# A change to a kernel

A Trainium2 kernel in raw Bass. Each change is traced through the code before it is run; then its result is given, and at the end why.

## The inputs

From the reference program:

~~~python
kernel_name = 'mk_seq_postln_d2_jaxref_r8_aa3fa8'
~~~

The reference program's inputs, by name, type and shape:

~~~text
L0_attn_x: float32 [4, 512, 128]
L0_attn_W_dkv: float32 [128, 32]
L0_attn_W_uk: float32 [32, 512]
L0_attn_W_uv: float32 [32, 512]
L0_attn_W_dq: float32 [128, 64]
L0_attn_W_uq: float32 [64, 512]
L0_attn_W_qr: float32 [64, 256]
L0_attn_W_kr: float32 [128, 32]
L0_attn_W_out: float32 [512, 128]
L0_attn_idx_wq: float32 [128, 256]
L0_attn_idx_wk: float32 [128, 64]
L0_attn_idx_w: float32 [4]
L0_attn_raw_delta: float32 [16]
L0_ffn_input_ids: int32 [2, 64]
L0_ffn_gate_w: float32 [16, 128]
L0_ffn_gate_b: float32 [16]
L0_ffn_w13: float32 [16, 128, 128]
L0_ffn_w2: float32 [16, 128, 64]
L0_ffn_w13_s: float32 [128, 128]
L0_ffn_w2_s: float32 [128, 64]
L1_attn_in_proj_w: float32 [512, 128]
L1_attn_conv_w: float32 [256, 1, 4]
L1_attn_conv_b: float32 [256]
L1_attn_x_proj_w: float32 [40, 256]
L1_attn_dt_proj_w: float32 [256, 8]
L1_attn_dt_proj_b: float32 [256]
L1_attn_A_log: float32 [256, 16]
L1_attn_D: float32 [256]
L1_attn_out_proj_w: float32 [128, 256]
L1_ffn_wg: float32 [128, 8]
L1_ffn_W: float32 [8, 128, 128]
L1_ffn_b: float32 [8, 128]
~~~

## The kernel

This version passes the check below. Parts that the changes do not touch are left out, as marked.

~~~python
from contextlib import ExitStack, contextmanager
import numpy as np
import concourse.bass as bass
from concourse import mybir
F32 = mybir.dt.float32
F16 = mybir.dt.float16
BF16 = mybir.dt.bfloat16
U32 = mybir.dt.uint32
ALU = mybir.AluOpType
ACT = mybir.ActivationFunctionType
AX = mybir.AxisListType
B, L, D = 4, 512, 128
P = 128
NT = L // P
# ... lines 15 to 23 left out
NE, INTER, TOP_E = 16, 64, 4
ROUTE = 2.5
DI, DS, DCONV, DTR = 256, 16, 4, 8
NE2 = 8
# ... lines 28 to 30 left out
ROWS_AHEAD = 4
LOG1P = (2.000000007877749, 0.6666631593507906, 0.4002485372356232, 0.2796141883332212, 0.28174657270344106)
class Signal:
    def __init__(self, sem, per, unit=1, first=0):
        self.sem, self.per, self.unit, self.first, self.k = sem, per, unit, first, 0
    def up(self):
        self.k = self.k % self.per + 1
        return self.unit
    def now(self, b):
        return self.at(b, self.k)
    def at(self, b, k):
        row, ahead = b if isinstance(b, tuple) else (b, 0)
        return row * (self.per * self.unit) + (self.first + k + ahead * self.per) * self.unit
# ... lines 44 to 49 left out
def build(nc, x, w128, w64, consts, setup_c, out, at128, at64, atc, ats):
    with ExitStack() as ctx:
        def sb(name, shape, dt=F32):
            return ctx.enter_context(nc.sbuf_tensor(name, shape, dt))
        def semaphore(name):
            return ctx.enter_context(nc.semaphore(name))
        def signal(name, per, unit=1, first=0):
            s = Signal(semaphore(name), per, unit, first)
            signals[name] = s
            return s
        signals = {}
        bank = [ctx.enter_context(nc.psum_tensor(f"bank{n}", [P, 512], F32)) for n in range(8)]
# ... lines 62 to 75 left out
        def w(name):
            return piece(W, at128, name)
# ... lines 78 to 94 left out
        one = sb("one", [P, 1])
        two = sb("two", [P, 1])
        eps = sb("eps", [P, 1])
        floor = sb("floor", [P, 1])
# ... lines 99 to 106 left out
        table = sb("table", [P, NT, 64])
        tparts = sb("tparts", [P, NT, 3, 64], BF16)
# ... lines 109 to 111 left out
        tres = score[:, :, :].rearrange("p a c -> p (a c)")[:, 0:512].rearrange("p (s n c) -> p s n c", s=2, n=NT)
# ... lines 113 to 158 left out
        XRT = sb("XRT", [P, L])
        Y2 = sb("Y2", [P, NT, D])
# ... lines 161 to 164 left out
        CB = big[:, :, :, :].rearrange("p k j t -> p (k j) t")
        SG = sb("SG", [P, 2, L])
        HT = sb("HT", [P, L])
        rt = HT[:, 0:6 * NT * NE].rearrange("p (k n e) -> p k n e", k=6, n=NT)
        req = SG[:, 1, 0:NT * NE * TOP_E].rearrange("p (n e k) -> p n e k", n=NT, e=NE)
        XP = sb("XP", [P, 2, L + DCONV - 1])
        SZ = sb("SZ", [P, 2, L])
        CV = sb("CV", [P, 2, L])
        U = sb("U", [P, 2, L])
        XD = sb("XD", [DTR + 2 * DS, L])
        CT = XD[0:NE, :]
# ... lines 176 to 179 left out
        ez, eu = big[:, 0, :, :], big[:, 1, :, :]
# ... lines 181 to 189 left out
        keep = sb("keep", [P, NT, NE2])
        gate = sb("gate", [P, NT, NE2])
        csum = sb("csum", [P, NE2])
# ... lines 193 to 198 stand in the diff
        idx_rows = nc.dram_tensor("idx_rows", [2, P * NREM], F16, kind="Internal").ap()
        comb_rows = nc.dram_tensor("comb_rows", [NE, L], F32, kind="Internal").ap()
        bc_rows = nc.dram_tensor("bc_rows", [2 * DS, L], F32, kind="Internal").ap()
# ... lines 202 to 206 left out
        hold_dve, hold_pe = semaphore("hold_vector"), semaphore("hold_tensor")
# ... lines 208 to 213 left out
        vec = signal("vector_step", PER["vec"])
        vec2 = signal("vector_step_rest", PER["vec2"])
        vec_k = signal("vector_step_keys", PER["vec_k"])
        act_s = signal("scalar_step", PER["act"])
        act_k = signal("scalar_step_keys", PER["act_k"])
        act2 = signal("scalar_step_rest", PER["act2"])
# ... lines 220 to 224 left out
        kr_sp = signal("kr_logs_ready", 1)
# ... lines 226 to 231 stand in the diff
        ix_used = signal("index_relu_used", 4 * NT)
# ... lines 233 to 280 left out
        comb_ok = signal("comb_ready", 1)
        ct_ps = signal("comb_t_in_psum", 1)
        ct_sb = signal("comb_t_in_sbuf", 1)
        ct_st = signal("comb_stored", 1, 16)
# ... lines 285 to 304 stand in the diff
        xd_sb = signal("xdbl_in_sbuf", 1)
# ... lines 306 to 325 left out
        gT_sb = signal("gates_t_in_sbuf", 1)
        bias_ps = signal("bias_in_psum", 1)
# ... lines 328 to 353 stand in the diff
            with fori(1, B - 1) as b:
# ... lines 355 to 361 left out
        def _(sp):
            def load(b):
                sp.dma_start(X[:, :, :], x[b].rearrange("(n p) d -> p n d", p=P)).then_inc(x_in.sem, x_in.up())
            def keys(b):
                for _ in range(KEY_PHASES):
                    yield
            def tiles(b, last=False):
                if not last:
                    sp.wait_ge(x_copied.sem, x_copied.at(b, 1))
                    sp.sem_inc(hold_sp, 1)
                    load(b + 1)
                for i in range(NT):
                    for _ in range(3):
                        yield
                    sp.wait_ge(idx_ok.sem, idx_ok.at(b, i + 1))
                    sp.dma_start(idx_rows[i % 2].rearrange("(q j) -> q j", j=NREM), idxh[:, :]).then_inc(idx_st.sem, idx_st.up())
                    sp.wait_ge(idx_st.sem, idx_st.at(b, i + 1))
                    of_chunk = idx_rows[i % 2].rearrange("(b c x) -> c b x", b=4, c=4)
                    for c in range(4):
                        sp.dma_start(ib[:, c, :].rearrange("p (b x) -> p b x", b=4),
                                     of_chunk[c].unsqueeze(0).to_broadcast([P, 4, 2 * P])).then_inc(ib_in[c].sem, ib_in[c].up())
                    for _ in range(TILE_PHASES - 4):
                        yield
                    if i == 0:
                        sp.wait_ge(attn_done.sem, attn_done.at(b, 0))
                    sp.wait_ge(psum_ok.sem, psum_ok.at(b, i + 1))
                    sp.wait_ge(ro_sb.sem, ro_sb.at(b, i + 1))
                    to = scr[i % 2].rearrange("(b x a) (h e) -> a b h x e", b=4, a=4, h=NH)
                    for a in range(4):
                        for bb in range(4):
                            p0 = 32 * a + 8 * bb
                            sp.dma_start(to[a, bb], RO[p0:p0 + 8, :, :]).then_inc(ro_st.sem, ro_st.up())
                    sp.wait_ge(ro_st.sem, ro_st.at(b, 16 * (i + 1)))
                    if i >= 1:
                        sp.wait_ge(on_ok.sem, on_ok.at(b, i))
                    sp.dma_start(RB[:, :, :].rearrange("p h e -> p (h e)"), scr[i % 2]).then_inc(rb_in.sem, rb_in.up())
                    yield
            def merges(b):
                for _ in range(MERGE_PHASES):
# ... lines 401 to 407 stand in the diff
                sp.wait_ge(ct_st.sem, ct_st.at(b, 1))
# ... lines 409 to 425 stand in the diff
                    for k in range(2):
                        src = bc_rows[k * DS + n:k * DS + n + 1, :].to_broadcast([P, L])
                        row_in = (b_in, c_in)[k][n % ROWS_AHEAD]
# ... lines 429 to 435 stand in the diff
# ... lines 436 to 448 left out
        def _(pe):
            mm = pe.matmul
            def turn(o, i_, k=P):
                return pe.transpose(o, i_, ident[0:k, 0:k])
# ... lines 453 to 464 left out
            def keys(b):
# ... lines 466 to 481 left out
                for i in range(NT):
                    mm(bank[0][:, i * 64:(i + 1) * 64], XT[:, i * P:(i + 1) * P], w("kv"), start=True, stop=True)
                for i in range(1, NT):
# ... lines 485 to 490 stand in the diff
                pe.sem_inc(hold_pe, 1)
                for i in range(NT):
                    m = turn(bank[1][:, i * P:(i + 1) * P], KD[:, i, :, :].rearrange("p a c -> p (a c)"))
                m.then_inc(kt_ps.sem, kt_ps.up())
                yield
            def tiles(b):
                for i in range(NT):
# ... lines 498 to 651 left out
# ... lines 652 to 657 stand in the diff
# ... lines 658 to 668 left out
            def rest(b, alone=False):
# ... lines 670 to 673 left out
                for i in range(NT):
# ... lines 675 to 714 stand in the diff
                yield
                pe.wait_ge(rT_sb.sem, rT_sb.at(b, 2))
                for k in range(2):
                    mm(bank[5 + k][:, :], w("inp")[:, k * P:(k + 1) * P], XRT[:, :], start=True, stop=True).then_inc(xz_ps.sem, xz_ps.up())
                yield
# ... lines 720 to 728 stand in the diff
                    m = mm(bank[7][0:40, :], w("xp")[:, j, :], U[:, j, :], start=(j == 0), stop=(j == 1))
# ... lines 730 to 733 left out
# ... lines 734 to 742 stand in the diff
# ... lines 743 to 750 left out
                for i in range(NT):
                    for j in range(2):
                        m = mm(bank[7][:, i * P:(i + 1) * P], YG[:, j, i * P:(i + 1) * P], w("op")[:, j, :],
# ... lines 754 to 765 stand in the diff
                    o = bank[7][:, 64 + i * NE2:64 + (i + 1) * NE2]
                    mm(o, tri_bf[:, :], mk_bf[:, i, :], start=True, stop=False)
# ... lines 768 to 772 left out
# ... lines 773 to 779 stand in the diff
                pe.sem_inc(hold_pe, 1)
# ... lines 781 to 793 stand in the diff
            for h in range(NH):
                m = mm(bank[0][0:64, h * DC:(h + 1) * DC], wh("uqT")[:, h, :], wh("ukT")[:, h, :],
# ... lines 796 to 805 left out
        def _(act):
# ... lines 807 to 813 left out
            def keys(b):
                act.wait_ge(xt_ps.sem, xt_ps.at(b, 1))
                A(XT[:, :], bank[0][:, :], ACT.Copy).then_inc(xt_sb.sem, xt_sb.up())
                yield
                for k, dst in enumerate((KI[:, :], QI[:, 0, :], QI[:, 1, :], CQ[:, :])):
                    act.wait_ge(proj_ps.sem, proj_ps.at(b, k + 1))
                    src = bank[1][0:64, :] if k == 3 else bank[1 + k][:, :]
                    A(dst, src, ACT.Copy).then_inc(proj_sb.sem, proj_sb.up())
                act.wait_ge(kv_ps.sem, kv_ps.at(b, 1))
# ... lines 823 to 828 stand in the diff
            def tiles(b):
                for i in range(NT):
# ... lines 831 to 929 left out
# ... lines 930 to 935 stand in the diff
                act.wait_ge(oT_ps.sem, oT_ps.at(b, NT))
                A(OT[:, :, :].rearrange("p a c -> p (a c)"), bank[4][:, 256:512], ACT.Copy).then_inc(oT_sb.sem, oT_sb.up())
                yield
            def norm_scale(b, k):
                act.wait_ge(var_ok.sem, var_ok.at(b, k))
                A(lnv[:, :], mv[:, :, 1], ACT.Ln, bias=eps[:, :]).then_inc(act2.sem, act2.up())
                act.wait_ge(act2.sem, act2.at(b, act2.k))
                A(rstd[:, :], lnv[:, :], ACT.Exp, scale=-0.5).then_inc(rstd_ok.sem, rstd_ok.up())
# ... lines 944 to 981 stand in the diff
                yield
                act.wait_ge(rT_ps.sem, rT_ps.at(b, 2))
                A(XRT[:, :], bank[5][:, :], ACT.Copy).then_inc(rT_sb.sem, rT_sb.up())
                yield
                for k in range(2):
                    act.wait_ge(xz_ps.sem, xz_ps.at(b, k + 1))
                    A(XP[:, k, DCONV - 1:], bank[5 + k][:, :], ACT.Copy).then_inc(xz_sb.sem, xz_sb.up())
# ... lines 989 to 1010 stand in the diff
                act.wait_ge(act2.sem, act2.now(b))
                A(dt_b, dt_a, ACT.Exp, scale=-1.0).then_inc(act2.sem, act2.up())
                act.wait_ge(act2.sem, act2.now(b))
# ... lines 1014 to 1019 stand in the diff
                for n in range(DS):
                    for j in range(2):
                        if n >= 2:
                            act.wait_ge(scan_ok.sem, scan_ok.at(b, n - 1))
                        decay = bank[2 * (n % 2) + j][:, :] if alone else dA[:, n % 2, j, :]
# ... lines 1025 to 1032 stand in the diff
                A(XRT[:, :], bank[5][:, :], ACT.Copy).then_inc(rT_sb.sem, rT_sb.up())
                yield
                act.wait_ge(pm_ok.sem, pm_ok.at(b, 1))
                A(pr[:, 1, :, :], pr[:, 0, :, :], ACT.Exp).then_inc(pe_ok.sem, pe_ok.up())
# ... lines 1037 to 1048 stand in the diff
            A(Aneg[:, :, :].rearrange("p a c -> p (a c)"), w("alog").rearrange("p a c -> p (a c)"),
              ACT.Exp).then_inc(s_seta, 1)
# ... lines 1051 to 1063 left out
        def _(pool):
            def keys(b):
                for _ in range(KEY_PHASES):
                    yield
            def tiles(b):
                pool.wait_ge(attn_done.sem, attn_done.at(b, 0))
                pool.wait_ge(x_in.sem, x_in.at(b, 1))
                pool.wait_ge(xt_ps.sem, xt_ps.at(b, 1))
                pool.sem_inc(hold_pool, 1)
                pool.tensor_copy(Y1[:, :, :], X[:, :, :]).then_inc(x_copied.sem, x_copied.up())
                for _ in range(NT * TILE_PHASES):
                    yield
            def merges(b):
                for _ in range(MERGE_PHASES):
                    yield
            def close(b):
# ... lines 1080 to 1096 stand in the diff
                        pool.wait_ge(del_ok.sem, del_ok.at(b, 1))
                        row_in = b_in[n % ROWS_AHEAD]
                        pool.wait_ge(row_in.sem, row_in.at(b, n // ROWS_AHEAD + 1))
# ... lines 1100 to 1108 left out
            rows_loop(keys, tiles, merges, close, rest, pool.Fori)
        @block.vector
# ... lines 1111 to 1116 stand in the diff
                    dve.wait_ge(ol_ps.sem, ol_ps.at(b[0], 2 * NT))
# ... lines 1118 to 1132 left out
                m.then_inc(vec_k.sem, vec_k.up())
                dve.wait_ge(vec_k.sem, vec_k.now(b))
                for k in range(2):
# ... lines 1136 to 1152 stand in the diff
                dve.wait_ge(vec.sem, vec.now(b))
                TT(dm[:, 0, :], ml[:, :], mj[:, :], ALU.subtract)
# ... lines 1155 to 1178 left out
            def tiles(b):
# ... lines 1180 to 1202 left out
                def top8(t, r):
# ... lines 1204 to 1213 left out
                    dve.wait_ge(vec.sem, vec.now(b))
                for i in range(NT):
# ... lines 1216 to 1221 stand in the diff
                    top8(i, 2)
# ... lines 1223 to 1304 left out
                    if i < NT - 1:
# ... lines 1306 to 1311 stand in the diff
                yield
            def norm_sums(b, Y):
                dve.sem_inc(hold_dve, 1)
                for i in range(NT):
                    m = dve.bn_stats(stats[:, i, :], Y[:, i, :])
                m.then_inc(vec2.sem, vec2.up())
                dve.wait_ge(vec2.sem, vec2.at(b, vec2.k))
                dve.sem_inc(hold_dve, 1)
                for i in range(NT):
                    m = dve.bn_aggr(mv[:, i, :], stats[:, i, :])
                m.then_inc(var_ok.sem, var_ok.up())
                dve.wait_ge(var_ok.sem, var_ok.at(b, var_ok.k))
# ... lines 1324 to 1329 left out
            def close(b):
# ... lines 1331 to 1334 left out
                norm_sums(b, Y1)
                dve.wait_ge(rest_done.sem, rest_done.at(b, 0))
# ... lines 1337 to 1342 stand in the diff
                dve.wait_ge(vec2.sem, vec2.now(b))
                dve.reciprocal(rt[:, 2, :, :], rt[:, 1, :, :]).then_inc(vec2.sem, vec2.up())
# ... lines 1345 to 1351 stand in the diff
                m.then_inc(vec2.sem, vec2.up())
# ... lines 1353 to 1373 left out
                STT(out=rt[:, 5, :, :], in0=rt[:, 4, :, :], scalar=ROUTE,
# ... lines 1375 to 1395 stand in the diff
                norm_sums(b, Y2)
# ... lines 1397 to 1401 left out
                for j in range(2):
# ... lines 1403 to 1406 left out
                    for k in range(1, DCONV):
                        done = cv_ok if k == DCONV - 1 else vec2
                        STT(out=CV[:, j, :], in0=XP[:, j, k:k + L], scalar=cw[:, k:k + 1], in1=CV[:, j, :],
                                 op0=ALU.mult, op1=ALU.add).then_inc(done.sem, done.up())
# ... lines 1411 to 1425 stand in the diff
                for j in range(2):
# ... lines 1427 to 1433 stand in the diff
                m.then_inc(dtx_ok.sem, dtx_ok.up())
# ... lines 1435 to 1444 left out
# ... lines 1445 to 1450 stand in the diff
                dve.wait_ge(vec2.sem, vec2.now(b))
                TT(DU[:, :, :], DEL[:, :, :], U[:, :, :], ALU.mult).then_inc(del_ok.sem, del_ok.up())
# ... lines 1453 to 1490 left out
# ... lines 1491 to 1496 stand in the diff
                norm_sums(b, Y2)
# ... lines 1498 to 1543 left out
# ... lines 1544 to 1549 stand in the diff
                dve.wait_ge(vec2.sem, vec2.now(b))
                for i in range(NT):
                    for k in range(2):
# ... lines 1553 to 1564 stand in the diff
# ... lines 1565 to 1618 left out
            dve.sem_inc(attn_done.sem, 1)
            dve.sem_inc(rest_done.sem, 1)
# ... lines 1621 to 1631 stand in the diff
        a = np.asarray(a)
        where[name] = (off, a.shape[0], a.shape[1:])
# ... lines 1634 to 1673 left out
    rows = lambda v: np.broadcast_to(v[None, :], (P, v.shape[0]))
# ... lines 1675 to 1706 left out
~~~

## The check

Each version is built for the chip and then run in the instruction-level simulator with its race detector on. The run must end, and the outputs must be finite and agree with the reference within bounds. A version can fail by a data race, a semaphore race, a deadlock, NaN or inf, wrong values, a read of memory that it has not written, or a refusal by the build. The simulator fills memory that was never written with NaN and refuses most reads of bytes that still belong to an earlier tile.

## Change 1, to the kernel above

~~~diff
--- before.py
+++ after.py
@@ -193,6 +193,7 @@
         SG_turn = (SG, G[:, :, :].rearrange("p (k n) c -> p k (n c)", k=2),
                    GT[:, 0, :, :].rearrange("p (k n) c -> p k (n c)", k=2))
         HT_turn = (HT[:, :], KI[:, :], XT[:, :])
+        GU_turn = (U[:, 0, :], U[:, 1, :], SZ[:, 0, :])
         GTs = CT[0:NE2, :]
         OUT = CV[:, :, :].rearrange("p j t -> p (j t)")[:, 0:NT * D].rearrange("p (n d) -> p n d", n=NT)
         scr = nc.dram_tensor("rows_bounce", [2, P, NH * 34], F32, kind="Internal").ap()
@@ -226,6 +227,7 @@
         kv_in = signal("kv_dup_ready", 1)
         kt_ps = signal("kt_in_psum", 1)
         kt_sb = signal("kt_in_sbuf", 1)
+        parts_k = signal("table_parts_step", 4)
         parts_ok = signal("table_parts_ready", 1)
         ix_ps = signal("index_scores_in_psum", 4 * NT)
         ix_relu = signal("index_relu_ready", 4 * NT)
@@ -285,20 +287,18 @@
         cb_sb = signal("comb_spread", 2, 16)
         ga_ps = signal("gate_in_psum", 9)
         up_ps = signal("up_in_psum", 9)
-        ga_used = signal("gate_used", 9)
+        gm_ok = signal("gate_clamped", 9)
+        gx_ok = signal("gate_in_sbuf", 9)
+        ga_used = signal("gate_times_up_ready", 9)
         sg_ok = signal("gate_sigmoid_ready", 9)
         hu_ok = signal("hidden_ready", 9)
-        ht_ok = signal("hidden_scaled", 8)
+        ht_ok = signal("gate_times_up_scaled", 8)
         y_part = signal("expert_out_part", 9)
         xz_ps = signal("xz_in_psum", 4)
         xz_sb = signal("xz_in_sbuf", 2)
-        zl_ok = signal("z_logs_ready", 2)
-        zm_ok = signal("z_log_sigmoid_ready", 2)
         ze_ok = signal("z_sigmoid_ready", 2)
         sz_ok = signal("z_gate_ready", 2)
         cv_ok = signal("conv_ready", 2)
-        ul_ok = signal("u_logs_ready", 2)
-        um_ok = signal("u_log_sigmoid_ready", 2)
         ue_ok = signal("u_sigmoid_ready", 2)
         u_ok = signal("u_ready", 2)
         xd_ps = signal("xdbl_in_psum", 1)
@@ -328,26 +328,35 @@
         e_ps = signal("top1_out_in_psum", 2 * NT)
         e_used = signal("top1_out_used", 2 * NT)
         def weave(first, second):
+            step = 0
             live = [first, second]
             while live:
                 for g in list(live):
-                    if next(g, "end") == "end":
-                        live.remove(g)
+                    for _ in range(2 if g is second and step in TWICE else 1):
+                        if g in live and next(g, "end") == "end":
+                            live.remove(g)
+                step += 1
         def both(first, second):
             while True:
                 ended = [next(g, "end") == "end" for g in (first, second)]
                 if all(ended):
                     return
                 yield
-        def turn_of(alone, p):
-            return p % 3 if alone else 0
+        def turns(alone):
+            return 3 if alone else 1
         first_bank = (5, 0, 2)
         def row_after(b):
             return (b, 1)
         def rows_loop(keys, tiles, merges, close, rest, fori):
             def attention(b, last=False):
-                yield from tiles(b)
-                yield from (merges(b) if last else both(merges(b), keys(row_after(b))))
+                tile_phases = tiles(b)
+                for _ in range(NT * TILE_PHASES - 1):
+                    next(tile_phases)
+                    yield
+                def row_end():
+                    yield from tile_phases
+                    yield from merges(b)
+                yield from (row_end() if last else both(row_end(), keys(row_after(b))))
             weave(keys(0), iter(()))
             weave(attention(0), iter(()))
             close(0)
@@ -401,7 +410,7 @@
                     yield
             def rest(b, alone=False):
                 sp.wait_ge(rest_done.sem, rest_done.at(b, 0))
-                for _ in range(ROUTE_PHASES - 1):
+                for _ in range(ROUTE_PHASES):
                     yield
                 sp.wait_ge(ct_sb.sem, ct_sb.at(b, 1))
                 sp.dma_start(comb_rows, CT[:, :]).then_inc(ct_st.sem, ct_st.up())
@@ -409,17 +418,15 @@
                 for e in range(2):
                     src = comb_rows.rearrange("(p e) t -> e p t", e=2)[e].unsqueeze(0).to_broadcast([64, NE // 2, L])
                     sp.dma_start(CB[64 * e:64 * e + 64, :, :], src).then_inc(cb_sb.sem, cb_sb.up())
-                yield
-                for _ in range(EXPERT_PHASES + NORM_PHASES + SCAN_IN_PHASES - 3):
+                for _ in range(EXPERT_PHASES - 2 + NORM_PHASES + SCAN_IN_PHASES - 4):
                     yield
                 sp.wait_ge(xd_sb.sem, xd_sb.at(b, 1))
                 sp.dma_start(bc_rows, XD[DTR:DTR + 2 * DS, :]).then_inc(xd_st.sem, xd_st.up())
                 sp.wait_ge(xd_st.sem, xd_st.at(b, 1))
                 for n in range(DS):
                     if n == ROWS_AHEAD:
-                        yield
-                        yield
-                        yield
+                        for _ in range(6):
+                            yield
                     if n >= ROWS_AHEAD:
                         sp.wait_ge(dBu_ok.sem, dBu_ok.at(b, n - ROWS_AHEAD + 1))
                         sp.wait_ge(hC_ok.sem, hC_ok.at(b, n - ROWS_AHEAD + 1))
@@ -429,7 +436,7 @@
                         sp.dma_start(BC[:, n % ROWS_AHEAD, k, :], src).then_inc(row_in.sem, row_in.up())
                     if n >= ROWS_AHEAD:
                         yield
-                for _ in range(ROWS_AHEAD + SCAN_OUT_PHASES + NORM_PHASES + TOP1_PHASES):
+                for _ in range(ROWS_AHEAD + SCAN_OUT_PHASES + NORM_PHASES + TOP1_PHASES - 1):
                     yield
                 sp.wait_ge(rest_done.sem, rest_done.at(b, 1))
                 sp.dma_start(out[b].rearrange("(n p) d -> p n d", p=P), OUT).then_inc(out_stored.sem, out_stored.up())
@@ -485,6 +492,7 @@
                     m = mm(bank[0][0:64, 256 + 32 * i:288 + 32 * i], XT[:, i * P - 64:i * P], w("kv")[:, 0:DC],
                            start=True, stop=True)
                 m.then_inc(kv_ps.sem, kv_ps.up())
+                yield
                 yield
                 pe.wait_ge(kv_in.sem, kv_in.at(b, 1))
                 pe.wait_ge(proj_sb.sem, proj_sb.at(b, 4))
@@ -652,6 +660,7 @@
                     yield
             def merges(b):
                 yield
+                yield
                 merge_turn(b, NT - 1)
                 merge_out(b, NT - 1)
                 yield
@@ -675,40 +684,39 @@
                     m = mm(bank[7][:, i * NE:(i + 1) * NE], XRT[:, i * P:(i + 1) * P], w("gate"), start=True, stop=True)
                 m.then_inc(rl_ps.sem, rl_ps.up())
                 yield
-                pe.wait_ge(comb_ok.sem, comb_ok.at(b, 1))
-                pe.sem_inc(hold_pe, 1)
-                for i in range(NT):
-                    m = turn(bank[7][0:NE, i * P:(i + 1) * P], rt[:, 5, i, :])
-                m.then_inc(ct_ps.sem, ct_ps.up())
-                yield
-                def second(p):
-                    free = ht_ok if p < 8 else hu_ok
-                    pe.wait_ge(free.sem, free.at(b, p + 1))
-                    kk = P if p < 8 else 64
-                    wt = w("w2")[:, p, :] if p < 8 else w("w2s")[0:64, :]
+                T, lag = turns(alone), 1 + alone
+                def second(k):
+                    pe.wait_ge(hu_ok.sem, hu_ok.at(b, k + 1))
+                    kk = P if k >= 1 else 64
+                    wt = w("w2")[:, k - 1, :] if k >= 1 else w("w2s")[0:64, :]
                     pe.sem_inc(hold_pe, 1)
                     for i in range(NT):
-                        m = mm(bank[7][:, i * P:(i + 1) * P], HT_turn[turn_of(alone, p)][0:kk, i * P:(i + 1) * P], wt,
-                               start=(p == 0 and i == 0), stop=(p == 8), skip_group_check=True)
+                        m = mm(bank[7][:, i * P:(i + 1) * P], HT_turn[k % T][0:kk, i * P:(i + 1) * P], wt,
+                               start=(k == 0 and i == 0), stop=(k == 8), skip_group_check=True)
                     m.then_inc(y_part.sem, y_part.up())
-                for p in range(9):
-                    pe.wait_ge(ct_sb.sem, ct_sb.at(b, 1))
-                    if p >= 1 + 2 * alone:
-                        pe.wait_ge(ga_used.sem, ga_used.at(b, p - 2 * alone))
-                    rows = P if p < 8 else 64
-                    k0 = first_bank[turn_of(alone, p)]
-                    wg = w("w1g")[:, p, :] if p < 8 else w("w1sg")
-                    wu = w("w1u")[:, p, :] if p < 8 else w("w1su")
+                for k in range(9):
+                    if k >= T:
+                        pe.wait_ge(ga_used.sem, ga_used.at(b, k - T + 1))
+                    rows = P if k >= 1 else 64
+                    k0 = first_bank[k % T]
+                    wg = w("w1g")[:, k - 1, :] if k >= 1 else w("w1sg")
+                    wu = w("w1u")[:, k - 1, :] if k >= 1 else w("w1su")
                     mm(bank[k0][0:rows, :], wg, XRT[:, :], start=True, stop=True).then_inc(ga_ps.sem, ga_ps.up())
-                    if p >= 1 + 2 * alone:
-                        pe.wait_ge(hu_ok.sem, hu_ok.at(b, p - 2 * alone))
                     mm(bank[k0 + 1][0:rows, :], wu, XRT[:, :], start=True, stop=True).then_inc(up_ps.sem, up_ps.up())
                     yield
-                    if p >= 1 + alone:
-                        second(p - 1 - alone)
-                    yield
-                for p in range(8 - alone, 9):
-                    second(p)
+                    if k == 0:
+                        pe.wait_ge(comb_ok.sem, comb_ok.at(b, 1))
+                        pe.sem_inc(hold_pe, 1)
+                        for i in range(NT):
+                            m = turn(bank[7][0:NE, i * P:(i + 1) * P], rt[:, 5, i, :])
+                        m.then_inc(ct_ps.sem, ct_ps.up())
+                    if k == lag:
+                        pe.wait_ge(ct_sb.sem, ct_sb.at(b, 1))
+                    if k >= lag:
+                        second(k - lag)
+                    yield
+                for k in range(9 - lag, 9):
+                    second(k)
                 yield
                 yield
                 turn_rows(b, 2)
@@ -720,9 +728,8 @@
                 for k in range(2, 4):
                     pe.wait_ge(xz_sb.sem, xz_sb.at(b, k - 1))
                     mm(bank[3 + k][:, :], w("inp")[:, k * P:(k + 1) * P], XRT[:, :], start=True, stop=True).then_inc(xz_ps.sem, xz_ps.up())
-                yield
-                yield
-                yield
+                for _ in range(3):
+                    yield
                 pe.wait_ge(u_ok.sem, u_ok.at(b, 2))
                 pe.sem_inc(hold_pe, 1)
                 for j in range(2):
@@ -734,9 +741,8 @@
                 pe.sem_inc(hold_pe, 1)
                 for j in range(2):
                     mm(bank[5 + j][:, :], w("dtw")[0:DTR, j * P:(j + 1) * P], XD[0:DTR, :], start=True, stop=True).then_inc(dt_ps.sem, dt_ps.up())
-                yield
-                yield
-                yield
+                for _ in range(5):
+                    yield
                 for n in range(DS + 1):
                     if n == 1:
                         pe.wait_ge(dtx_ok.sem, dtx_ok.at(b, 1))
@@ -754,12 +760,18 @@
                                start=(j == 0), stop=(j == 1))
                 m.then_inc(op_ps.sem, op_ps.up())
                 yield
+                yield
                 turn_rows(b, 3)
                 pe.wait_ge(rT_sb.sem, rT_sb.at(b, 3))
                 for i in range(NT):
                     m = mm(bank[7][:, i * NE2:(i + 1) * NE2], XRT[:, i * P:(i + 1) * P], w("wg"), start=True, stop=True)
                 m.then_inc(rl_ps.sem, rl_ps.up())
                 yield
+                def top1_out(i):
+                    for k in range(2):
+                        mm(bank[TOP1_BANKS[i][k]][:, :], XRT[:, i * P:(i + 1) * P], w("ew")[:, k * 512:(k + 1) * 512],
+                           start=True, stop=True).then_inc(e_ps.sem, e_ps.up())
+                top1_out(0)
                 yield
                 pe.wait_ge(mk_ok.sem, mk_ok.at(b, 1))
                 for i in range(NT):
@@ -773,7 +785,7 @@
                 pe.wait_ge(gate_ok.sem, gate_ok.at(b, 1))
                 pe.sem_inc(hold_pe, 1)
                 for i in range(NT):
-                    m = turn(bank[5][0:NE2, i * P:(i + 1) * P], gate[:, i, :])
+                    m = turn(bank[7][0:NE2, i * P:(i + 1) * P], gate[:, i, :])
                 m.then_inc(gT_ps.sem, gT_ps.up())
                 yield
                 pe.wait_ge(gT_sb.sem, gT_sb.at(b, 1))
@@ -781,13 +793,19 @@
                 for i in range(NT):
                     m = mm(bank[7][:, i * P:(i + 1) * P], GTs[:, i * P:(i + 1) * P], w("eb")[0:NE2, :], start=True, stop=True)
                 m.then_inc(bias_ps.sem, bias_ps.up())
-                for i in range(NT):
-                    for k in range(2):
-                        if i >= 1:
-                            pe.wait_ge(e_used.sem, e_used.at(b, 2 * i + k - 1))
-                        mm(bank[5 + k][:, :], XRT[:, i * P:(i + 1) * P], w("ew")[:, k * 512:(k + 1) * 512],
-                                     start=True, stop=True).then_inc(e_ps.sem, e_ps.up())
-                    yield
+                yield
+                top1_out(1)
+                yield
+                pe.wait_ge(e_used.sem, e_used.at(b, 2))
+                pe.sem_inc(hold_pe, 1)
+                top1_out(2)
+                pe.wait_ge(e_used.sem, e_used.at(b, 4))
+                pe.sem_inc(hold_pe, 1)
+                yield
+                pe.wait_ge(e_used.sem, e_used.at(b, 5))
+                pe.sem_inc(hold_pe, 1)
+                top1_out(3)
+                yield
                 yield
                 yield
             pe.wait_ge(s_load, 64)
@@ -823,6 +841,7 @@
                 kr = bank[0][:, 0:256].rearrange("p (n c) -> p n c", n=NT)[:, :, 32:64]
                 softplus_logs(b, act_k, kr, [kr_e[:, s, :, :] for s in range(3)], kr_sp)
                 yield
+                yield
                 act.wait_ge(kt_ps.sem, kt_ps.at(b, 1))
                 A(KT[:, :], bank[1][:, :], ACT.Copy).then_inc(kt_sb.sem, kt_sb.up())
                 yield
@@ -930,6 +949,7 @@
                     A(RO[:, :, 0:DC], bank[1][:, 0:256].rearrange("p (x c) -> p x c", x=8), ACT.Copy).then_inc(ro_sb.sem, ro_sb.up())
                     yield
             def merges(b):
+                yield
                 act.wait_ge(dm_ok.sem, dm_ok.at(b, NT))
                 A(em[:, :, :], dm[:, :, :], ACT.Exp, scale=SCALE).then_inc(em_ok.sem, em_ok.up())
                 yield
@@ -944,38 +964,46 @@
             def close(b):
                 norm_scale(b, 1)
             def rest(b, alone=False):
-                def sigmoid_logs(src, dst, done):
-                    A(dst, src, ACT.Abs).then_inc(act2.sem, act2.up())
-                    act.wait_ge(act2.sem, act2.now(b))
-                    A(dst, dst, ACT.Exp, scale=-1.0).then_inc(act2.sem, act2.up())
-                    act.wait_ge(act2.sem, act2.now(b))
-                    A(dst, dst, ACT.Ln, bias=one[:, :][0:dst.shape[0], :]).then_inc(done.sem, done.up())
-                def sigmoid_of(src, dst):
+                def clamped(src, dst, done):
                     low = floor[:, :][0:dst.shape[0], :]
-                    A(dst, src, ACT.Relu, bias=low).then_inc(act2.sem, act2.up())
-                    act.wait_ge(act2.sem, act2.now(b))
+                    A(dst, src, ACT.Relu, bias=low).then_inc(done.sem, done.up())
+                def sigmoid_logs(dst):
+                    low = floor[:, :][0:dst.shape[0], :]
                     A(dst, dst, ACT.Exp, scale=-1.0, bias=low).then_inc(act2.sem, act2.up())
                     act.wait_ge(act2.sem, act2.now(b))
                     A(dst, dst, ACT.Ln, bias=one[:, :][0:dst.shape[0], :]).then_inc(act2.sem, act2.up())
                     act.wait_ge(act2.sem, act2.now(b))
+                def sigmoid(src, logs, dst, done):
+                    clamped(src, logs, act2)
+                    act.wait_ge(act2.sem, act2.now(b))
+                    sigmoid_logs(logs)
+                    A(dst, logs, ACT.Exp, scale=-1.0).then_inc(done.sem, done.up())
                 act.wait_ge(rest_done.sem, rest_done.at(b, 0))
                 act.wait_ge(rT_ps.sem, rT_ps.at(b, 1))
                 A(XRT[:, :], bank[5][:, :], ACT.Copy).then_inc(rT_sb.sem, rT_sb.up())
                 act.wait_ge(rl_ps.sem, rl_ps.at(b, 1))
                 A(rt[:, 0, :, :], bank[7][:, 0:NT * NE].rearrange("p (n e) -> p n e", n=NT), ACT.Exp, scale=-1.0).then_inc(rl_e.sem, rl_e.up())
                 yield
-                act.wait_ge(ct_ps.sem, ct_ps.at(b, 1))
-                A(CT[:, :], bank[7][0:NE, :], ACT.Copy).then_inc(ct_sb.sem, ct_sb.up())
-                yield
-                for p in range(9):
-                    rows = P if p < 8 else 64
-                    SGp, k0 = SG_turn[turn_of(alone, p)], first_bank[turn_of(alone, p)]
-                    act.wait_ge(ga_ps.sem, ga_ps.at(b, p + 1))
-                    sigmoid_of(bank[k0][0:rows, :], SGp[0:rows, 0, :])
-                    if p >= 1 + 2 * alone:
-                        act.wait_ge(ht_ok.sem, ht_ok.at(b, p - 2 * alone))
-                    A(SGp[0:rows, 1, :], SGp[0:rows, 0, :], ACT.Exp, scale=-1.0).then_inc(sg_ok.sem, sg_ok.up())
-                    yield
+                T = turns(alone)
+                for k in range(9):
+                    rows = P if k >= 1 else 64
+                    SGk, k0 = SG_turn[k % T], first_bank[k % T]
+                    act.wait_ge(ga_ps.sem, ga_ps.at(b, k + 1))
+                    clamped(bank[k0][0:rows, :], SGk[0:rows, 0, :], gm_ok)
+                    if k >= 3:
+                        act.wait_ge(hu_ok.sem, hu_ok.at(b, k - 2))
+                    A(GU_turn[k % 3][0:rows, :], bank[k0][0:rows, :], ACT.Copy).then_inc(gx_ok.sem, gx_ok.up())
+                    yield
+                    act.wait_ge(gm_ok.sem, gm_ok.at(b, k + 1))
+                    sigmoid_logs(SGk[0:rows, 0, :])
+                    if k == 0:
+                        act.wait_ge(comb_ok.sem, comb_ok.at(b, 1))
+                    if k >= T:
+                        act.wait_ge(hu_ok.sem, hu_ok.at(b, k - T + 1))
+                    A(SGk[0:rows, 1, :], SGk[0:rows, 0, :], ACT.Exp, scale=-1.0).then_inc(sg_ok.sem, sg_ok.up())
+                    if k == 0:
+                        act.wait_ge(ct_ps.sem, ct_ps.at(b, 1))
+                        A(CT[:, :], bank[7][0:NE, :], ACT.Copy).then_inc(ct_sb.sem, ct_sb.up())
                     yield
                 yield
                 norm_scale(b, 2)
@@ -989,22 +1017,16 @@
                 yield
                 for k in range(2):
                     act.wait_ge(xz_ps.sem, xz_ps.at(b, k + 3))
-                    sigmoid_logs(bank[5 + k][:, :], ez[:, k, :], zl_ok)
+                    sigmoid(bank[5 + k][:, :], ez[:, k, :], SZ[:, k, :], ze_ok)
                 yield
                 for j in range(2):
                     act.wait_ge(cv_ok.sem, cv_ok.at(b, j + 1))
-                    sigmoid_logs(CV[:, j, :], eu[:, j, :], ul_ok)
-                yield
-                for k in range(2):
-                    act.wait_ge(zm_ok.sem, zm_ok.at(b, k + 1))
-                    A(SZ[:, k, :], ez[:, k, :], ACT.Exp).then_inc(ze_ok.sem, ze_ok.up())
-                yield
-                for j in range(2):
-                    act.wait_ge(um_ok.sem, um_ok.at(b, j + 1))
-                    A(U[:, j, :], eu[:, j, :], ACT.Exp).then_inc(ue_ok.sem, ue_ok.up())
+                    sigmoid(CV[:, j, :], eu[:, j, :], U[:, j, :], ue_ok)
+                yield
                 yield
                 act.wait_ge(xd_ps.sem, xd_ps.at(b, 1))
                 A(XD[:, :], bank[7][0:40, :], ACT.Copy).then_inc(xd_sb.sem, xd_sb.up())
+                yield
                 yield
                 act.wait_ge(dtx_ok.sem, dtx_ok.at(b, 1))
                 A(dt_a, dt_x, ACT.Abs).then_inc(act2.sem, act2.up())
@@ -1014,6 +1036,7 @@
                 A(dt_c, dt_b, ACT.Ln, bias=two[:, :]).then_inc(act2.sem, act2.up())
                 act.wait_ge(act2.sem, act2.now(b))
                 A(dt_c, dt_c, ACT.Exp, scale=-1.0).then_inc(dt_sp.sem, dt_sp.up())
+                yield
                 yield
                 yield
                 act.wait_ge(del_ok.sem, del_ok.at(b, 1))
@@ -1025,8 +1048,8 @@
                         A(decay, DEL[:, j, :], ACT.Exp, scale=Aneg[:, j, n:n + 1]).then_inc(dA_ok.sem, dA_ok.up())
                     if n >= 1:
                         yield
-                yield
-                yield
+                for _ in range(4):
+                    yield
                 norm_scale(b, 3)
                 yield
                 act.wait_ge(rT_ps.sem, rT_ps.at(b, 3))
@@ -1037,12 +1060,13 @@
                 yield
                 yield
                 act.wait_ge(gT_ps.sem, gT_ps.at(b, 1))
-                A(GTs[:, :], bank[5][0:NE2, :], ACT.Copy).then_inc(gT_sb.sem, gT_sb.up())
-                yield
-                for i in range(NT):
-                    yield
-                norm_scale(b, 4)
-                yield
+                A(GTs[:, :], bank[7][0:NE2, :], ACT.Copy).then_inc(gT_sb.sem, gT_sb.up())
+                yield
+                yield
+                for i in range(NT):
+                    if i == NT - 1:
+                        norm_scale(b, 4)
+                    yield
                 yield
             act.wait_ge(s_load, 64)
             A(dl[:, 0, :], w("rawd"), ACT.Exp, scale=-1.0).then_inc(s_seta, 1)
@@ -1080,17 +1104,16 @@
                 pass
             def rest(b, alone=False):
                 pool.wait_ge(rest_done.sem, rest_done.at(b, 0))
-                for _ in range(ROUTE_PHASES + 1):
-                    yield
-                for p in range(8):
-                    pool.wait_ge(hu_ok.sem, hu_ok.at(b, p + 1))
-                    if p >= 1 + 2 * alone:
-                        pool.wait_ge(y_part.sem, y_part.at(b, p - 2 * alone))
+                for _ in range(ROUTE_PHASES + 2):
+                    yield
+                for k in range(1, 9):
+                    pool.wait_ge(ga_used.sem, ga_used.at(b, k + 1))
                     pool.wait_ge(cb_sb.sem, cb_sb.at(b, 2))
-                    pool.tensor_tensor(HT_turn[turn_of(alone, p)], SG_turn[turn_of(alone, p)][:, 1, :], CB[:, p, :], ALU.mult).then_inc(ht_ok.sem, ht_ok.up())
-                    yield
-                    yield
-                for _ in range(EXPERT_PHASES - 17 + NORM_PHASES + SCAN_IN_PHASES):
+                    GUk = GU_turn[k % 3]
+                    pool.tensor_tensor(GUk, GUk, CB[:, k - 1, :], ALU.mult).then_inc(ht_ok.sem, ht_ok.up())
+                    yield
+                    yield
+                for _ in range(EXPERT_PHASES - 18 + NORM_PHASES + SCAN_IN_PHASES):
                     yield
                 for n in range(DS):
                     if alone:
@@ -1111,6 +1134,7 @@
         def _(dve):
             TT, TS, STT, CP = dve.tensor_tensor, dve.tensor_scalar, dve.scalar_tensor_tensor, dve.tensor_copy
             def keys(b):
+                yield
                 yield
                 yield
                 if isinstance(b, tuple):
@@ -1136,17 +1160,19 @@
                     TT(KD[:, :, k, DC:DC + HALF], krot[:, 0, :, 0:HALF], krot[:, 1, :, HALF:DR], ALU.subtract)
                     m = TT(KD[:, :, k, DC + HALF:64], krot[:, 0, :, HALF:DR], krot[:, 1, :, 0:HALF], ALU.add)
                 m.then_inc(kv_in.sem, kv_in.up())
-                CP(tparts[:, :, 0, :], table[:, :, :]).then_inc(vec_k.sem, vec_k.up())
-                dve.wait_ge(vec_k.sem, vec_k.now(b))
-                TT(tres[:, 0, :, :], table[:, :, :], tparts[:, :, 0, :], ALU.subtract).then_inc(vec_k.sem, vec_k.up())
-                dve.wait_ge(vec_k.sem, vec_k.now(b))
-                CP(tparts[:, :, 1, :], tres[:, 0, :, :]).then_inc(vec_k.sem, vec_k.up())
-                dve.wait_ge(vec_k.sem, vec_k.now(b))
-                TT(tres[:, 1, :, :], tres[:, 0, :, :], tparts[:, :, 1, :], ALU.subtract).then_inc(vec_k.sem, vec_k.up())
-                dve.wait_ge(vec_k.sem, vec_k.now(b))
+                yield
+            def split_table(b):
+                dve.wait_ge(kv_in.sem, kv_in.at(b, 1))
+                CP(tparts[:, :, 0, :], table[:, :, :]).then_inc(parts_k.sem, parts_k.up())
+                dve.wait_ge(parts_k.sem, parts_k.now(b))
+                TT(tres[:, 0, :, :], table[:, :, :], tparts[:, :, 0, :], ALU.subtract).then_inc(parts_k.sem, parts_k.up())
+                dve.wait_ge(parts_k.sem, parts_k.now(b))
+                CP(tparts[:, :, 1, :], tres[:, 0, :, :]).then_inc(parts_k.sem, parts_k.up())
+                dve.wait_ge(parts_k.sem, parts_k.now(b))
+                TT(tres[:, 1, :, :], tres[:, 0, :, :], tparts[:, :, 1, :], ALU.subtract).then_inc(parts_k.sem, parts_k.up())
+                dve.wait_ge(parts_k.sem, parts_k.now(b))
                 CP(tparts[:, :, 2, :], tres[:, 1, :, :]).then_inc(parts_ok.sem, parts_ok.up())
                 dve.wait_ge(parts_ok.sem, parts_ok.now(b))
-                yield
             def merge_a(b, i):
                 dve.wait_ge(rb_in.sem, rb_in.at(b, i + 1))
                 TT(mj[:, :], ml[:, :], RB[:, :, 32], ALU.max).then_inc(vec.sem, vec.up())
@@ -1216,6 +1242,7 @@
                     W0 = first_width(i)
                     c0 = 96 - W0
                     if i == 0:
+                        split_table(b)
                         index_sum(0)
                         top8(0, 0)
                         top8(0, 1)
@@ -1306,6 +1333,7 @@
                         top8(i + 1, 1)
                     yield
             def merges(b):
+                yield
                 merge_a(b, NT - 1)
                 yield
                 merge_b(b, NT - 1)
@@ -1337,6 +1365,7 @@
                 norm_rows(b, Y1, 1, XR, attn_done)
             def rest(b, alone=False):
                 dve.wait_ge(s_later, 16)
+                yield
                 dve.wait_ge(rest_done.sem, rest_done.at(b, 0))
                 dve.wait_ge(rl_e.sem, rl_e.at(b, 1))
                 TS(rt[:, 1, :, :], rt[:, 0, :, :], 1.0, None, ALU.add).then_inc(vec2.sem, vec2.up())
@@ -1345,7 +1374,6 @@
                 dve.wait_ge(vec2.sem, vec2.now(b))
                 TT(rt[:, 3, :, :], rt[:, 2, :, :], w("gb").unsqueeze(1).to_broadcast([P, NT, NE]), ALU.add).then_inc(vec2.sem, vec2.up())
                 dve.wait_ge(vec2.sem, vec2.now(b))
-                yield
                 dve.sem_inc(hold_dve, 1)
                 for i in range(NT):
                     m = dve.max(r8[:, i, :], rt[:, 3, i, :])
@@ -1375,21 +1403,32 @@
                          in1=rs[:, 1, :].unsqueeze(2).to_broadcast([P, NT, NE]), op0=ALU.mult, op1=ALU.mult).then_inc(comb_ok.sem, comb_ok.up())
                 dve.wait_ge(comb_ok.sem, comb_ok.now(b))
                 yield
-                yield
-                for p in range(9):
-                    rows = P if p < 8 else 64
-                    SGp, k0 = SG_turn[turn_of(alone, p)], first_bank[turn_of(alone, p)]
-                    yield
-                    dve.wait_ge(sg_ok.sem, sg_ok.at(b, p + 1))
-                    TT(SGp[0:rows, 1, :], SGp[0:rows, 1, :], bank[k0][0:rows, :], ALU.mult).then_inc(ga_used.sem, ga_used.up())
-                    dve.wait_ge(ga_used.sem, ga_used.now(b))
-                    dve.wait_ge(up_ps.sem, up_ps.at(b, p + 1))
-                    if p == 8:
-                        dve.wait_ge(y_part.sem, y_part.at(b, 8 - 2 * alone))
-                    dst = SGp[:, 1, :] if p < 8 else HT_turn[turn_of(alone, p)][0:rows, :]
-                    TT(dst, SGp[0:rows, 1, :], bank[k0 + 1][0:rows, :], ALU.mult).then_inc(hu_ok.sem, hu_ok.up())
-                    dve.wait_ge(hu_ok.sem, hu_ok.now(b))
-                    yield
+                T, lag = turns(alone), 1 + alone
+                def hidden(k):
+                    rows = P if k >= 1 else 64
+                    dve.wait_ge(sg_ok.sem, sg_ok.at(b, k + 1))
+                    if k >= 1:
+                        dve.wait_ge(ht_ok.sem, ht_ok.at(b, k))
+                    else:
+                        dve.wait_ge(ct_ps.sem, ct_ps.at(b, 1))
+                        dve.wait_ge(ga_used.sem, ga_used.at(b, 1))
+                    if k >= T:
+                        dve.wait_ge(y_part.sem, y_part.at(b, k - T + 1))
+                    TT(HT_turn[k % T][0:rows, :], SG_turn[k % T][0:rows, 1, :], GU_turn[k % 3][0:rows, :],
+                       ALU.mult).then_inc(hu_ok.sem, hu_ok.up())
+                for k in range(9):
+                    rows, k0 = P if k >= 1 else 64, first_bank[k % T]
+                    if k >= lag:
+                        hidden(k - lag)
+                    if k >= 1:
+                        yield
+                    dve.wait_ge(gx_ok.sem, gx_ok.at(b, k + 1))
+                    dve.wait_ge(up_ps.sem, up_ps.at(b, k + 1))
+                    TT(GU_turn[k % 3][0:rows, :], GU_turn[k % 3][0:rows, :], bank[k0 + 1][0:rows, :], ALU.mult).then_inc(ga_used.sem, ga_used.up())
+                    yield
+                for k in range(9 - lag, 9):
+                    hidden(k)
+                yield
                 dve.wait_ge(y_part.sem, y_part.at(b, 9))
                 TT(Y2[:, :, :], bank[7][:, :].rearrange("p (n d) -> p n d", n=NT), XR[:, :, :], ALU.add).then_inc(vec2.sem, vec2.up())
                 dve.wait_ge(vec2.sem, vec2.now(b))
@@ -1411,15 +1450,6 @@
                         dve.wait_ge(done.sem, done.now(b))
                 yield
                 for j in range(2):
-                    dve.wait_ge(zl_ok.sem, zl_ok.at(b, j + 1))
-                    STT(out=ez[:, j, :], in0=bank[5 + j][:, :], scalar=0.0, in1=ez[:, j, :],
-                                   op0=ALU.min, op1=ALU.subtract).then_inc(zm_ok.sem, zm_ok.up())
-                yield
-                for j in range(2):
-                    dve.wait_ge(ul_ok.sem, ul_ok.at(b, j + 1))
-                    STT(out=eu[:, j, :], in0=CV[:, j, :], scalar=0.0, in1=eu[:, j, :],
-                                   op0=ALU.min, op1=ALU.subtract).then_inc(um_ok.sem, um_ok.up())
-                for j in range(2):
                     dve.wait_ge(ze_ok.sem, ze_ok.at(b, j + 1))
                     TT(SZ[:, j, :], SZ[:, j, :], bank[5 + j][:, :], ALU.mult).then_inc(sz_ok.sem, sz_ok.up())
                 yield
@@ -1427,7 +1457,8 @@
                     dve.wait_ge(ue_ok.sem, ue_ok.at(b, j + 1))
                     TT(U[:, j, :], U[:, j, :], CV[:, j, :], ALU.mult).then_inc(u_ok.sem, u_ok.up())
                     dve.wait_ge(u_ok.sem, u_ok.now(b))
-                yield
+                for _ in range(3):
+                    yield
                 for j in range(2):
                     dve.wait_ge(dt_ps.sem, dt_ps.at(b, j + 1))
                     m = TS(dt_x[:, j, :], bank[5 + j][:, :], dtb2[:, j:j + 1], None, ALU.add)
@@ -1445,6 +1476,7 @@
                 for c in LOG1P[3:0:-1]:
                     STT(out=dt_b, in0=dt_b, scalar=c, in1=dt_c, op0=ALU.add, op1=ALU.mult).then_inc(vec2.sem, vec2.up())
                     dve.wait_ge(vec2.sem, vec2.now(b))
+                yield
                 STT(out=dt_b, in0=dt_b, scalar=LOG1P[0], in1=dt_a, op0=ALU.add, op1=ALU.mult).then_inc(vec2.sem, vec2.up())
                 dve.wait_ge(vec2.sem, vec2.now(b))
                 STT(out=DEL[:, :, :], in0=dt_x, scalar=0.0, in1=dt_b, op0=ALU.max, op1=ALU.add).then_inc(vec2.sem, vec2.up())
@@ -1491,6 +1523,7 @@
                 TT(YG[:, :, :], CV[:, :, :], SZ[:, :, :], ALU.mult).then_inc(yg_ok.sem, yg_ok.up())
                 dve.wait_ge(yg_ok.sem, yg_ok.now(b))
                 yield
+                yield
                 dve.wait_ge(op_ps.sem, op_ps.at(b, 1))
                 TT(Y2[:, :, :], bank[7][:, :].rearrange("p (n d) -> p n d", n=NT), XR[:, :, :], ALU.add).then_inc(vec2.sem, vec2.up())
                 dve.wait_ge(vec2.sem, vec2.now(b))
@@ -1544,6 +1577,7 @@
                 dve.wait_ge(vec2.sem, vec2.now(b))
                 CP(cum_bf[:, :], cum[:, :]).then_inc(vec2.sem, vec2.up())
                 dve.wait_ge(vec2.sem, vec2.now(b))
+                yield
                 yield
                 dve.wait_ge(bias_ps.sem, bias_ps.at(b, 1))
                 TT(Y2[:, :, :], bank[7][:, :].rearrange("p (n d) -> p n d", n=NT), XR[:, :, :], ALU.add).then_inc(vec2.sem, vec2.up())
@@ -1553,12 +1587,12 @@
                         dve.wait_ge(e_ps.sem, e_ps.at(b, 2 * i + k + 1))
                         for e in range(4):
                             done = e_used if e == 3 else vec2
-                            STT(out=Y2[:, i, :], in0=bank[5 + k][:, e * P:(e + 1) * P], scalar=gate[:, i, 4 * k + e:4 * k + e + 1],
+                            STT(out=Y2[:, i, :], in0=bank[TOP1_BANKS[i][k]][:, e * P:(e + 1) * P], scalar=gate[:, i, 4 * k + e:4 * k + e + 1],
                                 in1=Y2[:, i, :], op0=ALU.mult, op1=ALU.add).then_inc(done.sem, done.up())
                             dve.wait_ge(done.sem, done.now(b))
-                    yield
-                norm_sums(b, Y2)
-                yield
+                    if i == NT - 1:
+                        norm_sums(b, Y2)
+                    yield
                 norm_rows(b, Y2, 4, OUT, rest_done)
                 yield
             for t in (QBD[:, :, :, :, :], PBD[:, :, :, :, :], XP[:, :, :]):
@@ -1621,11 +1655,13 @@
             rows_loop(keys, tiles, merges, close, rest, dve.Fori)
         for name, s in signals.items():
             assert s.k == s.per, f"{name} rises {s.k} times in a batch row, not {s.per}"
-PER = {"vec": 85, "vec2": 70, "vec_k": 6, "act": 8, "act2": 42, "act_k": 2}
+PER = {"vec": 85, "vec2": 70, "vec_k": 2, "act": 8, "act2": 37, "act_k": 2}
 SET_SIN = 5
 SET_VEC = 11
-KEY_PHASES, TILE_PHASES, MERGE_PHASES = 3, 14, 2
-ROUTE_PHASES, EXPERT_PHASES, NORM_PHASES, SCAN_IN_PHASES, SCAN_OUT_PHASES, TOP1_PHASES = 2, 19, 1, 9, 1, 10
+KEY_PHASES, TILE_PHASES, MERGE_PHASES = 4, 14, 3
+ROUTE_PHASES, EXPERT_PHASES, NORM_PHASES, SCAN_IN_PHASES, SCAN_OUT_PHASES, TOP1_PHASES = 2, 18, 2, 10, 3, 8
+TWICE = (33, 39, 56)
+TOP1_BANKS = ((5, 6), (2, 3), (5, 6), (7, 5))
 def pack(pieces, rows):
     where, cols, off = {}, [], 0
     for name, a in pieces.items():
~~~

### Trace

1. The diff, hunk by hunk.
   - `GU_turn` names `U[:,0]`, `U[:,1]`, `SZ[:,0]`.
   - Signals: `parts_k`, `gm_ok`, `gx_ok` are new; `zl/zm/ul/um` are removed.
   - `weave` advances its second generator twice at steps 33, 39 and 56. `attention` starts the next row's keys one phase earlier.
   - SP: new phase counts. PE: a keys yield and a merges yield, the expert loop reordered with the shared expert at k=0, yield counts, and top1 over `TOP1_BANKS` with gT in bank 7.
   - ACT: `clamped`, `sigmoid_logs`, `sigmoid`; raw gate copied to GU; z and u sigmoids; GTs from bank 7.
   - Pool scales GU by CB.
   - DVE: `split_table` moves into tiles, `hidden(k)` is new, the log-sigmoid STTs go, top1 reads the new banks.
   - PER and the phase constants change.

2. Counters. act2: the old z/u logs gave 2x4=8, the new ones give 3x4=12. Experts gave 3x9=27 and now give 2x9=18. 42-8+12-27+18=37, as written. vec_k loses four and becomes 2; `parts_k` rises 4. gm, gx, ga, sg and hu rise 9; ht rises 8 (k=1..8). No assert fires.

3. Experts with T=1, lag=1, phases counted from the start of rest.
   - PE at k runs the gate and up matmuls in phase 2k+1. ACT clamps and copies in 2k+1, and runs the logs and Exp in 2k+2. DVE runs `hidden(k-1)` in 2k+1 and gate times up in 2k+2. Pool handles k=1 in phase 4.
   - k=1: PE waits `ga_used` 1, from DVE phase 2. `hidden(0)` in phase 3 waits `sg_ok` 1 (ACT phase 2), `ct_ps` (PE phase 2) and `ga_used` 1. ACT's Exp in phase 4 waits `hu_ok` 1.
   - k=4: `hidden(3)` waits sg 4, ht 3, y_part 3. y_part 3 is `second(2)`, PE phase 8, and `hidden(3)` is in phase 9.
   - k=8: `hidden(8)` and `second(8)` fall in phase 19 and y_part 9 is read in phase 20. No cycle.

4. Experts alone, T=3, lag=2. At k=3 PE waits `ga_used` 1 for banks 5/6 and ACT waits `hu_ok` 1, given by `hidden(0)` in DVE's iteration 2. At k=8, `second(6)` waits `hu_ok` 7, from DVE's iteration 8, which needs y_part 4, already issued. `hidden(7)` and `hidden(8)` follow after the loop, as do the matching `second` calls. Closed.

5. Is any GU slot rewritten too early? The copy for k=3 waits `hu_ok.at(b, 1)`, the end of `hidden(0)`, slot 0's last reader. k=8 waits `hu_ok` 6, which is `hidden(5)`, and both are slot 2. Slots 0 to 2 at the row start held U and SZ of the previous row; `rest_done` covers their readers.

6. Routing scratch: `rt` is HT and `req` is `SG[:,1]`. ACT's early clamp writes only `SG[:,0]`; its write of `SG[:,1]` waits `comb_ok`. `hidden(0)` writes HT after `ct_ps`, so PE has read `rt[:,5]`. This early overlap is guarded by exactly those two waits.

7. Banks in the experts. DVE waits `gx_ok` before `ga_used`, and ScalarE is strict FIFO by the Trainium skill's PSUM page, so the clamp's read of bank k0 is covered too when PE reuses it. Bank 7 holds ct first; PE waits `ct_sb` at k==lag before `second(0)`, whose first matmul has start=True. By that same page it clears the whole bank's bits, and the other column blocks overwrite. Weights shift to index k-1 and the shared one keeps 64 rows. Values agree: sigmoid(g) times (g*u*comb), with GU the unclamped gate.

8. The z and u parts. CB shares memory with ez/eu. ACT writes ez after the norm, which follows y_part 9, hu 9 and ht 8, so Pool's CB reads have ended. Bank 5/6 z values live until DVE's `sz_ok`; PE's `u_ok` wait comes later on DVE. The clamped form computes exp(-max(z,-c)), then Ln and Exp, which is finite.

9. Keys. DVE `kv_in` sits in phase 3, PE kt and ACT KT in phase 3. `split_table` waits `kv_in` and runs first in tiles; its later use of `tres` inside `score` precedes `index_sum(0)` on DVE. A PE wait on `parts_ok` would be met without any PE tile result.

10. Row end. Tile phase 55 and keys phase 0 share step 55; merge_a on DVE and em on ACT fall at 57, merge_b and PE `merge_turn` at 58, with the merge first in `both`. No cycle. Could keys' proj write bank 1 while ACT still copies RO from it? Keys needs XT, and ACT's XT copy follows the RO copy in its FIFO. What guards bank 0 at step 55 is in left-out lines.

11. Top1 banks. Rest has 61 phases; after steps 33 and 39 phase = step+2. PE `top1_out(1)` is phase 56, step 54; bank 2/3 use by the last tile at its phase 11 is in left-out lines. The other side is printed: `e_used` 2 guards banks 5/6 before `top1_out(2)`, `e_used` 4 guards banks 2/3 before keys project into them at step 56, and `e_used` 5 guards bank 5 before `top1_out(3)`. Bank 7's bias is read by DVE before any `e_used`. DVE i=1 is phase 57, the same step as PE's wait for 4, and its e_ps 3, 4 came a step earlier; i=2 is phase 58, with PE's wait for 5. No cycle.

12. gT in bank 7: `gate_ok` follows DVE's read of the sums there, and bias waits `gT_sb`. `top1_out(0)` in bank 5 follows `rT_sb` 3; bank 6's earlier readers precede `op_ps`.

13. SP counts: 2+16+2+6=26 to the XD store, the phase of ACT's XD copy (24 plus two yields). 6 more give 32, the scan start; Pool gives 4+16+12=32 as well. 32+12+16=60 at the out store. ACT `norm_scale(b, 4)` and DVE `norm_sums` are both phase 59, `norm_rows` 60.

14. Forecast: no printed line yields a cycle, a wrong operand or an unguarded reuse. The riskiest new access is `top1_out(1)` into banks 2/3 during attention; its exit closes with `e_used.at(b, 4)`, while its entry rests on unprinted tile lines. If it fails, a PSUM race comes first. A pass is likelier.

Verdict before the run: it passes the check (chance of passing: 75 in 100).

### Result

The version failed with a data race.

~~~text
RaceCondition: Single-core race (core 0)
WRITE(SG) without proper synchronization with prior op READ(SG) which is Activation instruction #203, but this WRITE is only synchronized with Activation instructions through #202.
Prior Instruction I-9249 : ACT Activation wait:S[comb_ready]>=R[Activation_Activation_fori_fori_9132_i_snap_9135] out=[dt.float32@SG_set+512:[[1024, 64], [1, 512]]] in=[dt.float32@SG_set:[[1024, 64], [1, 512]], 0, -1, 0] func=ActivationFunctionType.Exp  update:S[gate_sigmoid_ready]++1
Current Instruction I-9268 : ACT Activation wait:S[gate_in_psum]>=R[Activation_tmp_9265] out=[dt.float32@SG_set:[[1024, 128], [1, 512]]] in=[dt.float32@bank5_set:[[512, 128], [1, 512]], dt.float32@floor_set:[[1, 128], [1, 1]], 1, 0] func=ActivationFunctionType.Relu  update:S[gate_clamped]++1
~~~

## Trying a fix

The READ, I-9249, is the ACT `Exp` of k=0: 64 rows, wait on `comb_ready`, input `SG[:,0]`. The WRITE, I-9268, is the clamp of k=1: 128 rows from bank 5 into `SG[:,0]`. With T=1 they share the slot. The clamp waits only `ga_ps` 2; PE issued that after `ga_used` 1, which DVE now gives after `gx_ok` 1 and `up_ps` 1. None follows `sg_ok` 1, so completion is known only through #202; the read is #203. The change took `sg_ok` out of the path to `ga_used`. Every later k repeats this: `ga_used` k follows no `sg_ok` k. Alone, T=3, `second(k - 3)` already orders the clamp. ACT must wait `sg_ok` k-T+1 before the clamp; putting it on DVE before `ga_used` would undo the reordered product.

~~~diff
--- before.py
+++ after.py
@@ -990,4 +990,6 @@
                     SGk, k0 = SG_turn[k % T], first_bank[k % T]
                     act.wait_ge(ga_ps.sem, ga_ps.at(b, k + 1))
+                    if k >= T:
+                        act.wait_ge(sg_ok.sem, sg_ok.at(b, k - T + 1))
                     clamped(bank[k0][0:rows, :], SGk[0:rows, 0, :], gm_ok)
                     if k >= 3:
~~~

The wait names the completion of the last `Exp` that read the slot about to be clamped, for T=1 and T=3. That `Exp` stands earlier in ACT's own program, so no cycle can arise, and no signal count or phase changes. The first fault came early in the experts, so a later one may have been hidden: likely places are `top1_out(1)` in banks 2/3 and `tparts` in `split_table`, both resting on left-out lines. A pass remains likelier. Chance of passing: 77 in 100.

The patched version passed the check.

The pass confirms that the added wait orders each clamp behind the last `Exp` on its slot and that no later fault was hidden from the check; the patched version was not run on a chip. The patch cures the fault. At T=1 it gives up any overlap of that `Exp` with the next clamp; at T=3 it repeats order already present. The reordered product stays. No other printed line needed mending for the check to pass. The worry about `top1_out(1)`, in step 14 and again in the fix, and the fix's worry about `tparts` were guesses at left-out lines.

## Why change 1 failed

The deciding rule is the message's: on ScalarE, a same-engine overwrite must be synchronized with the last reader's completion, by a wait or an explicit drain. Before the change, DVE's first product waited `sg_ok` p+1 before it raised `ga_used`, so `ga_ps` carried the completion of the `Exp` to the next clamp.

The Trainium skill gives ScalarE a strict FIFO queue but also overlap of back-to-back ACTIVATEs; its measured staleness is read after write. Harm from this write after read is unsettled and not run.

The trace in hindsight. Steps 3 to 6 failed to test the reuse of `SG[:,0]`. Step 5 asked "Is any GU slot rewritten too early?" but never asked it of SG. Step 6 came closest: "ACT's early clamp writes only `SG[:,0]`", then called the overlap "guarded by exactly those two waits", looking only at the routing scratch.

`hidden(0)`, the first DVE wait on `sg_ok`, comes after the product that raises `ga_used` 1. On later trips `hidden(k-1)` likewise waits `sg_ok` k only after `ga_used` k. The path through `second` and `hu_ok` that closes the gap with T=3 reaches only the Exp of step k-2 with T=1, one step short.

Step 7's FIFO argument covers instructions before the signalling copy; the Exp comes after it. Step 14's claim that no printed line yields an unguarded reuse is therefore false, and it weighed the wrong access as riskiest: the patched version passed with `top1_out(1)` untouched. The counts in step 2 hold.

To carry over. When a producer signal is moved earlier or stops waiting on another signal, list every buffer reuse that relied on it transitively, same-engine overwrites included, and trace each new chain to the buffer's last reader.
